# A change to a kernel

A Trainium2 kernel in raw Bass for eight cores. Each change is traced through the code before it is run; then its result is given, and at the end why.

## The inputs

The reference program's inputs, by name, type and shape, before any split over the cores:

~~~text
L0_attn_a_x: float32 [8, 2048, 1024]
L0_attn_a_Wq: float32 [1024, 1024]
L0_attn_a_Wk: float32 [1024, 1024]
L0_attn_a_Wv: float32 [1024, 1024]
L0_attn_b_norm1_w: float32 [1024]
L0_attn_b_Wq: float32 [1024, 1024]
L0_attn_b_Wk: float32 [1024, 1024]
L0_attn_b_Wv: float32 [1024, 1024]
L0_attn_b_beta_w: float32 [1024, 1]
L0_attn_b_beta_b: float32 [1]
L0_attn_b_Wo: float32 [1024, 1024]
L0_attn_b_alpha_logit: float32 [1024]
L0_attn_b_norm2_w: float32 [1024]
L0_attn_b_w_gate: float32 [1024, 2048]
L0_attn_b_w_up: float32 [1024, 2048]
L0_attn_b_w_down: float32 [2048, 1024]
L0_ffn_w_router: float32 [1024]
L0_ffn_W1: float32 [1024, 4096]
L0_ffn_b1: float32 [4096]
L0_ffn_W2: float32 [4096, 1024]
L0_ffn_b2: float32 [1024]
~~~

## The kernel

This version passes the check below. Parts that the changes do not touch are left out, as marked.

~~~python
import numpy as np
import ml_dtypes
from contextlib import ExitStack
import concourse.bass as bass
import concourse.mybir as mybir
from concourse.bass_utils import run_bass_kernel_spmd
F32 = mybir.dt.float32
BF16 = mybir.dt.bfloat16
I32 = mybir.dt.int32
AF = mybir.ActivationFunctionType
ALU = mybir.AluOpType
AX = mybir.AxisListType.X
BF = ml_dtypes.bfloat16
P = 128
B = 8
T = 2048
D = 1024
HID = 2048
FF = 4096
GAMMA = 0.96875
C2 = 256
NT = T // P
# ... lines 23 to 29 stand in the diff
HT = T // 2
def build_consts():
    c = {}
    c['ident16'] = np.eye(P, dtype=np.float32).astype(BF)
    c['ident32'] = np.eye(P, dtype=np.float32)
    c['ones32'] = np.ones((P, P), dtype=np.float32)
    jj = np.arange(P)[:, None]
    ii = np.arange(P)[None, :]
    c['mask_jle'] = (jj <= ii).astype(np.float32).astype(BF)
    c['mask_gt'] = (jj > ii).astype(np.float32).astype(BF)
    c['mask_jlt'] = (jj < ii).astype(np.float32).astype(BF)
    c['ones16'] = np.ones((P, 1), dtype=np.float32).astype(BF)
    tok = np.arange(P)[:, None] + P * np.arange(NT)[None, :]
    c['nlater'] = (T - 1 - tok).astype(np.float32)
    c['tokbig'] = (2 * T + tok).astype(np.float32)
    c['lane16'] = np.tile(np.arange(P, dtype=np.float32), (P, 1)).astype(BF)
    perm = np.zeros((P, 32), dtype=np.float32)
    perm[:, 0:8] = np.arange(8)
    perm[:, 8:15] = P * np.arange(1, 8)
    perm[:, 15:31] = P * np.arange(NT)
    perm[:, 31] = np.arange(P)
    c['perm'] = perm
# ... lines 52 to 58 stand in the diff
    [('ab_m_lst', 3)],
    [('a_wv1', 16), ('ab_xrl1', 64), ('ab_m_xadd', 64)],
    [('a_wq', 16), ('ab_vecs', 80), ('ab_wg0', 16)],
    [('a_wk', 16), ('ab_wv_ld', 16), ('ab_wu0', 16)],
# ... lines 63 to 71 left out
    [('a_ld2', 128), ('ab_bmm', 1), ('ab_m_gmm', 64)],
    [('a_ld3', 128), ('ab_bbv', 1), ('ab_m_umm', 64)],
    [('a_ld4', 128), ('ab_beta', 1), ('ab_m_pev', 64)],
    [('a_ld5', 128), ('ab_vmm', 32)],
# ... lines 76 to 83 stand in the diff
    [('a_qev', 16), ('ab_wos', 1)],
    [('a_stat', 32), ('ab_pmm', 64)],
    [('a_coef', 32), ('ab_pev', 64)],
    [('a_diag', 32), ('ab_invT', 4)],
    [('a_ymm', 32), ('ab_invTe', 4)],
    [('a_ysum', 16), ('ab_invA', 24)],
    [('a_ytr', 16), ('ab_invAe', 24)],
    [('a_yev', 16), ('ab_invC', 24)],
# ... lines 92 to 99 left out
    [('a_xlast', 32)],
# ... lines 101 to 197 left out
class Mem:
# ... lines 199 to 201 left out
    def sb(self, name, shape, dtype):
        return self.es.enter_context(self.nc.sbuf_tensor(name, list(shape), dtype))
    def ps(self, name, shape, dtype=F32):
        return self.es.enter_context(self.nc.psum_tensor(name, list(shape), dtype))
def build_nc():
# ... lines 207 to 212 stand in the diff
    cD = {}
    for nm, arr in consts.items():
        dt = BF16 if arr.dtype == BF else F32
        cD[nm] = nc.dram_tensor('c_' + nm, list(arr.shape), dt, kind='ExternalInput').ap()
    out = nc.dram_tensor('out', [T, D], F32, kind='ExternalOutput').ap()
    sel_dram = nc.dram_tensor('sel_dram', [T, SELW // 2], F32)
    y_dram = nc.dram_tensor('y_dram', [T, D], F32)
    upd_dram = nc.dram_tensor('upd_dram', [T // 2 + 1, D], F32)
    cD['zrow'] = nc.dram_tensor('c_zrow', [1, D], F32, kind='ExternalInput').ap()
# ... lines 222 to 230 stand in the diff
    for line in SIGNALS:
        h = b.es.enter_context(nc.semaphore(line[0][0]))
        base = 0
        for name, count in line:
            handles[name], bases[name], totals[name] = (h, base, count)
            base += count
    def sem(name):
        return handles[name]
    def at(name, count):
        return bases[name] + count
# ... lines 241 to 245 left out
    x_tok = b.sb('x_tok', (P, NT * D), F32)
    cS = {}
    for nm, arr in consts.items():
        dt = BF16 if arr.dtype == BF else F32
        cS[nm] = b.sb('cs_' + nm, arr.shape, dt)
# ... lines 251 to 258 left out
    idx_sel = b.sb('idx_sel', (P, 8), I32)
    w_sel = b.sb('w_sel', (P, 8), F32)
    fb1_s = b.sb('fb1_s', (P, FF // P), F32)
    mv = b.sb('a_mv', (P, 2 * B * NT), F32)
# ... lines 263 to 270 stand in the diff
    bn12 = mv[:, 0:12 * NT]
    ab_v8, ab_rec8, ab_sq8 = (dotw[:, k * 2 * NT:(k + 1) * 2 * NT] for k in range(3))
    m_rec, m_score, m_dot, m_a1, m_a2, m_red, m_nb, m_cum = (coef[:, k * NT:(k + 1) * NT] for k in range(8))
    arena = (nc.sbuf_base + 31) // 32 * 32
    def at_kib(name, shape, dtype, kib):
        return nc.alloc_sbuf_tensor_at(name, list(shape), dtype, offset=arena + int(kib * 1024))
# ... lines 277 to 294 left out
        at_.update(onehot=at_['sdg'], rowv=at_['sdg'] + 4, prm=at_['sdg'] + 5)
    MOD_SHAPE.update(onehot=((P, NT * P), BF16), rowv=((P, 16 * NT), BF16), prm=((P, 18 * NT), F32))
# ... lines 297 to 302 left out
    def stage_psum(name):
        es_ps = ExitStack()
        pa = [es_ps.enter_context(nc.psum_tensor(f'{name}_a{i}', [P, 512], F32)) for i in range(6)]
        pr = es_ps.enter_context(nc.psum_tensor(f'{name}_r', [P, 1024], F32))
        es_ps.close()
# ... lines 308 to 311 left out
    def center_router(v, r_bc):
        v.tensor_reduce(out=m_red[:, 0:1], in_=r_bc[:, :], axis=AX, op=ALU.add)
# ... lines 314 to 318 left out
    def router_dot_tile(v, inv, tt, i):
        ii = v.scalar_tensor_tensor(out=dot_scrs[inv][i % 2], in0=x_tok[:, tt * D:(tt + 1) * D], scalar=1.0, in1=r_bcs[inv][:, :],
# ... lines 321 to 324 left out
    def emit_attn_a():
# ... lines 326 to 329 left out
        x_last = at_kib('x_last', (P, 2 * D), F32, 48)
        ring = at_kib('ring', (P, 2 * NSLOT * D), F32, 48)
        wvd = at_kib('wvd', (P, D), F32, 32)
        s_fm = at_kib('s_fm', (P, 2 * T), F32, 32)
        decay = at_kib('decay', (P, T), F32, 100)
        wvs_bc = at_kib('wvs_bc', (P, D), F32, 112)
        ownln = at_kib('ownln', (P, D), BF16, 116)
# ... lines 337 to 350 stand in the diff
        mps = [es_ps.enter_context(nc.psum_tensor(f'mps{i}', [P, T], F32)) for i in range(2)]
        es_ps.close()
        y_fm3 = y_fm[:, :].rearrange('p (dt t) -> p dt t', dt=ND)
        def x_tile(n):
            slot = n % (2 * NSLOT)
            return ring[:, slot * D:(slot + 1) * D]
        def unit_of(n):
# ... lines 358 to 374 stand in the diff
            def load_unit(u):
                k = u % NSLOT
                s.dma_start(out=ring[:, 2 * k * D:2 * (k + 1) * D].rearrange('p (q d) -> p q d', q=2),
                            in_=x_all[2 * u:2 * u + 2, :, :].rearrange('q p d -> p q d')).then_inc(sem(f'a_ld{k}'), 16)
            load_unit(0)
            for h in range(4):
                s.dma_start(out=wv32[:, 2 * h * D:2 * (h + 1) * D].rearrange('p (k n) -> p k n', k=2),
                            in_=wD['aWv'].rearrange('(k p) n -> p k n', p=P)[:, 2 * h:2 * h + 2, :]).then_inc(sem(f'a_wv{h}'), 16)
            for u in range(1, NUNIT):
                if u >= NSLOT:
                    old = u - NSLOT
# ... lines 386 to 398 stand in the diff
            g.reg_mov(bc2_reg, T - 1)
            g.reg_mov(bcz_reg, T // 2)
            for nm in consts:
                g.dma_start(out=cS[nm][:, :], in_=cD[nm]).then_inc(sem('ld_c'), 16)
            g.wait_ge(sem('a_wvmm'), at('a_wvmm', 1))
            g.dma_start(out=wq16[:, :].rearrange('p (k n) -> p k n', k=ND),
                        in_=wD['aWq'].rearrange('(k p) n -> p k n', p=P)).then_inc(sem('a_wq'), 16)
            g.memset(half4[:, :], 0.5)
            g.drain()
            for gi in range(NGRP):
                tt = gi // 2
# ... lines 410 to 428 stand in the diff
                                in_=wD['aWk'].rearrange('(k p) n -> p k n', p=P)).then_inc(sem('a_wk'), 16)
            g.wait_ge(sem('a_ytr'), at('a_ytr', NT))
            g.dma_start(out=r_bcs[0][:, :], in_=wD['f_router'][0, :].partition_broadcast(P)).then_inc(sem('v0_ldr'), 16)
            g.dma_start(out=b2_bcs[0][:, :], in_=wD['fb2'][0, :].partition_broadcast(P)).then_inc(sem('v0_ldb2'), 16)
            g.dma_start(out=fb1_s[:, :], in_=wD['fb1']).then_inc(sem('ld_fb1'), 16)
            def state_product(c, side):
                tt = c + side * (NT // 2)
                sc = s_fm[:, (c % 2) * T:(c % 2 + 1) * T]
                g.tensor_tensor(out=x_tok[:, tt * D:(tt + 1) * D], in0=x_tok[:, tt * D:(tt + 1) * D],
                                in1=sc[:, side::2], op=ALU.mult).then_inc(sem('a_prod'), 1)
            def add_x(i):
                c, side = divmod(i, 2)
                tt = c + side * (NT // 2)
# ... lines 442 to 448 stand in the diff
                for side in range(2):
                    if c + side >= 2:
                        g.wait_ge(sem('a_dots'), at('a_dots', 2 * (c - 1) + side))
                    state_product(c, side)
                    add_x(2 * c + side)
# ... lines 454 to 456 left out
            g.dma_start(out=mod_buf[0]['w1'][:, :].rearrange('p (k n) -> p k n', k=ND),
                        in_=wD['fW1'].rearrange('(k p) n -> p k n', p=P)[:, :, 0:D]).then_inc(sem('v0_ldw1'), 16)
        @blk.scalar
        def attn_a_scalar(s):
            def stats(gi, between=None):
                js = [j for j in range(4) if j not in bn_tiles(gi)]
                s.drain()
                for q, j in enumerate(js):
                    n = tile_of(gi, j)
                    u = unit_of(n)
                    s.wait_ge(sem(f'a_ld{u % NSLOT}'), at(f'a_ld{u % NSLOT}', 16 * (u // NSLOT + 1)))
                    s.activation(out=scr_s[:, q * D:(q + 1) * D], in_=x_tile(n), func=AF.Identity, scale=-1.0 / D,
                                 accum_out=mv[:, 2 * n:2 * n + 1])
# ... lines 470 to 472 left out
                for q, j in enumerate(js):
                    n = tile_of(gi, j)
                    ii = s.activation(out=scr_s[:, q * D:(q + 1) * D], in_=x_tile(n), func=AF.Square,
                                      bias=mv[:, 2 * n:2 * n + 1], accum_out=mv[:, 2 * n + 1:2 * n + 2])
                ii.then_inc(sem('a_stat'), 1)
            def q_evict(tt):
                s.wait_ge(sem('a_qmm'), at('a_qmm', tt + 1))
                s.activation(out=x_tok[:, tt * D:(tt + 1) * D], in_=qps[:, :], func=AF.Identity, scale=32.0).then_inc(sem('a_qev'), 1)
# ... lines 481 to 485 left out
            for i in (*range(NT - 3), NT - 2, NT - 3, NT - 1):
                c, side = divmod(i, 2)
                tt = c + side * (NT // 2)
# ... lines 489 to 494 left out
                s.activation(out=scr_s[:, 0:D], in_=x_tok[:, tt * D:(tt + 1) * D], func=AF.Identity, scale=1.0 / (32.0 * D),
                             accum_out=ag2[:, 2 * tt:2 * tt + 1])
                s.drain()
                s.activation(out=scr_s[:, D:2 * D], in_=x_tok[:, tt * D:(tt + 1) * D], func=AF.Square, scale=-1.0 / 32.0,
                             bias=ag2[:, 2 * tt:2 * tt + 1], accum_out=ag2[:, 2 * tt + 1:2 * tt + 2]).then_inc(sem('a_tstat'), 1)
        @blk.tensor
        def attn_a_tensor(t):
            t.wait_ge(sem('ld_c'), at('ld_c', total('ld_c')))
            t.wait_ge(sem('a_wvdiag'), at('a_wvdiag', 1))
            for dt in range(ND):
                ii = t.matmul(qps[:, dt * P:(dt + 1) * P], lhsT=cS['ones32'][:, :], rhs=wvd[:, dt * P:(dt + 1) * P],
                              start=True, stop=True)
# ... lines 507 to 530 stand in the diff
                if tt == 0:
                    t.wait_ge(sem('a_wq'), at('a_wq', 16))
                    t.wait_ge(sem('a_coef'), at('a_coef', 1))
                else:
                    t.wait_ge(sem('a_qev'), at('a_qev', tt))
                t.wait_ge(sem('a_ownev'), at('a_ownev', tt + 1))
                for h in range(2):
                    for dt in range(ND):
                        ii = t.matmul(qps[:, h * 512:(h + 1) * 512], lhsT=ownfm[:, dt * P:(dt + 1) * P],
                                      rhs=wq16[:, dt * D + h * 512:dt * D + (h + 1) * 512],
                                      start=(dt == 0), stop=(dt == ND - 1))
# ... lines 542 to 561 stand in the diff
                        ii = t.matmul(mps[c % 2][:, nq * 512:(nq + 1) * 512], lhsT=wk16[:, dt * D + c * P:dt * D + (c + 1) * P],
                                      rhs=y_fm[:, dt * T + nq * 512:dt * T + (nq + 1) * 512],
                                      start=(dt == 0), stop=(dt == ND - 1))
                return ii
            own_project(NT - 1)
            y_transpose(NT - 1)
            t.wait_ge(sem('a_wk'), at('a_wk', 16))
            t.wait_ge(sem('a_yev'), at('a_yev', NT - 1))
            k_products(0, (0, 1)).then_inc(sem('a_mmm'), 1)
            k_products(0, (2,))
            t.wait_ge(sem('a_yev'), at('a_yev', NT))
            k_products(0, (3,)).then_inc(sem('a_mmm'), 1)
            t.wait_ge(sem('a_qev'), at('a_qev', NT))
# ... lines 575 to 580 left out
        def attn_a_vector(v):
            for dt in range(ND):
                if dt % 2 == 0:
                    v.wait_ge(sem(f'a_wv{dt // 2}'), at(f'a_wv{dt // 2}', 16))
                v.tensor_reduce(out=wvs_col[:, dt:dt + 1], in_=wv32[:, dt * D:(dt + 1) * D], axis=AX, op=ALU.add)
            def dots(gi, js):
                for j in js:
                    n = tile_of(gi, j)
                    u = unit_of(n)
                    v.wait_ge(sem(f'a_ld{u % NSLOT}'), at(f'a_ld{u % NSLOT}', 16 * (u // NSLOT + 1)))
                    v.scalar_tensor_tensor(out=scr_v[:, j % 2 * D:(j % 2 + 1) * D], in0=x_tile(n), scalar=1.0, in1=wvs_bc[:, :],
                                           op0=ALU.mult, op1=ALU.mult, accum_out=dotw[:, n:n + 1])
                    if j in bn_tiles(gi):
                        v.bn_stats(sbn[:, 12 * j:12 * j + 6], x_tile(n)[:, 0:512])
                        v.bn_stats(sbn[:, 12 * j + 6:12 * j + 12], x_tile(n)[:, 512:1024])
                v.drain()
            def bn_finish(gi):
                js = bn_tiles(gi)
                for j in js:
                    n = tile_of(gi, j)
                    v.bn_aggr(mv[:, 2 * n:2 * n + 2], sbn[:, 12 * j:12 * j + 12])
                v.drain()
                n0 = tile_of(gi, js[0])
                v.tensor_tensor(out=mv[:, 2 * n0:2 * n0 + 2 * len(js)], in0=mv[:, 2 * n0:2 * n0 + 2 * len(js)],
                                in1=cS['bn_scale'][:, 0:2 * len(js)], op=ALU.mult)
                v.drain()
            def coefs(gi):
                c0 = 4 * gi
                v.wait_ge(sem('a_stat'), at('a_stat', gi + 1))
                v.tensor_scalar(out=inv4[:, 0:4], in0=mv[:, 2 * c0 + 1:2 * c0 + 8:2], scalar1=D * 1e-05, scalar2=None, op0=ALU.add)
                v.drain()
                v.reciprocal(out=inv8[:, c0:c0 + 4], in_=inv4[:, 0:4])
# ... lines 613 to 639 stand in the diff
                else:
                    v.tensor_copy(y_fm3[:, :, tt * P:(tt + 1) * P], try3).then_inc(sem('a_yev'), 1)
            v.wait_ge(sem('ld_c'), at('ld_c', total('ld_c')))
            v.drain()
            for dt in range(ND):
                ii = v.tensor_scalar(out=wvd[:, dt * P:(dt + 1) * P], in0=cS['ident32'][:, :], scalar1=wvs_col[:, dt:dt + 1],
# ... lines 646 to 648 left out
            v.tensor_reduce(out=wvs_mean, in_=qps[:, :], axis=AX, op=ALU.add)
# ... lines 650 to 652 left out
            v.tensor_scalar(out=wvs_bc[:, :], in0=qps[:, :], scalar1=wvs_mean, scalar2=float(D), op0=ALU.add, op1=ALU.mult)
            v.drain()
            for tt in range(NT):
                dots(2 * tt, (0, 1))
# ... lines 657 to 672 stand in the diff
            own_evict(NT - 1)
            y_finish(NT - 1)
            y_evict(NT - 1)
            v.memset(decay[:, 0:2], 0.0)
            v.memset(decay[:, 2:HT + 2], GAMMA)
            v.drain()
            def router_dot(i):
                c, side = divmod(i, 2)
                tt = c + side * (NT // 2)
# ... lines 682 to 700 left out
            v.wait_ge(sem('a_xlast'), at('a_xlast', 32))
            for side in range(2):
                tt = ND - 1 + side * (NT // 2)
                v.tensor_tensor(out=x_tok[:, tt * D:(tt + 1) * D], in0=x_tok[:, tt * D:(tt + 1) * D],
                                in1=s_fm[:, T + side:2 * T:2], op=ALU.mult)
                v.drain()
                v.tensor_tensor(out=x_tok[:, tt * D:(tt + 1) * D], in0=x_tok[:, tt * D:(tt + 1) * D],
                                in1=x_last[:, side * D:(side + 1) * D], op=ALU.add).then_inc(sem('a_xsum'), 1)
# ... lines 709 to 713 left out
    def xn_block(s, tb):
# ... lines 715 to 720 left out
        for tt in range(4 * tb, 4 * tb + 4):
            s.activation(out=rows[:, tt % 4 * SELW:tt % 4 * SELW + D], in_=x_tok[:, tt * D:(tt + 1) * D], func=AF.Identity,
                         scale=st['rstd'][:, tt:tt + 1], bias=st['nmr'][:, tt:tt + 1]).then_inc(sem('v1_xn'), 1)
    def bn_tile_hook(v, tt):
        v.drain()
        v.bn_stats(bn12[:, 12 * tt:12 * tt + 6], x_tok[:, tt * D:tt * D + 512])
        v.bn_stats(bn12[:, 12 * tt + 6:12 * tt + 12], x_tok[:, tt * D + 512:(tt + 1) * D])
    bstat = inv8
# ... lines 729 to 751 left out
    def norm_stats(v, tt):
        v.wait_ge(sem(xin(tt)), at(xin(tt), total(xin(tt))))
        v.bn_stats(bn12[:, 12 * tt:12 * tt + 6], x_tok[:, tt * D:tt * D + 512])
        v.bn_stats(bn12[:, 12 * tt + 6:12 * tt + 12], x_tok[:, tt * D + 512:(tt + 1) * D])
    def norm_group_roots(v, g):
        lo, hi = NORM_GROUPS[g]
        n = hi - lo
        v.drain()
        for tt in range(lo, hi):
# ... lines 761 to 768 left out
        lo, hi = NORM_GROUPS[g]
# ... lines 770 to 772 left out
        lo, hi = NORM_GROUPS[g]
# ... lines 774 to 783 left out
    htr = [es_htr.enter_context(nc.psum_tensor(f'ab_ht{i}', [P, D], BF16)) for i in range(2)]
# ... lines 785 to 793 left out
    def h_evict(v, tt):
        v.wait_ge(sem('ab_htr'), at('ab_htr', tt + 1))
        sb, tl = divmod(tt, 4)
        v.tensor_tensor(out=h_fm[:, sb * 4096:(sb + 1) * 4096].rearrange('p (dt t) -> p dt t', dt=ND)[:, :, tl * P:(tl + 1) * P],
                        in0=htr[tt % 2][:, :].rearrange('p (dt t) -> p dt t', dt=ND),
                        in1=n1w.unsqueeze(2).to_broadcast([P, ND, P]), op=ALU.mult).then_inc(sem('ab_hev'), 1)
    def emit_mod(inv):
# ... lines 801 to 815 left out
        selv = sel_dram.ap()
# ... lines 817 to 824 left out
        es_ps = ExitStack()
        bc = es_ps.enter_context(nc.psum_tensor(V + 'bc', [P, T], F32))
        rk = es_ps.enter_context(nc.psum_tensor(V + 'rk', [P, 512], F32))
        selps = [es_ps.enter_context(nc.psum_tensor(V + f'selps{i}', [P, D], BF16)) for i in range(2)]
        pos = es_ps.enter_context(nc.psum_tensor(V + 'pos', [P, 512], F32))
        es_ps.close()
        es_ps = ExitStack()
        h1ps = [es_ps.enter_context(nc.psum_tensor(V + f'h1ps{i}', [P, 512], F32)) for i in range(4)]
        h2ps = [es_ps.enter_context(nc.psum_tensor(V + f'h2ps{i}', [P, 512], F32)) for i in range(4)]
        es_ps.close()
        @blk.gpsimd
        def mod_gpsimd(g):
# ... lines 837 to 839 left out
            for c in range(8):
                g.indirect_dma_start(out=sel32[:, c * SELW // 2:(c + 1) * SELW // 2], out_offset=None, in_=selv,
                                     in_offset=bass.IndirectOffsetOnAxis(idx_sel[:, c:c + 1], axis=0), bounds_check=bc2_reg,
                                     oob_is_err=True).then_inc(sem(V + f'gat{c}'), 16)
            g.dma_start(out=w2[:, :].rearrange('p (k n) -> p k n', k=ND),
                        in_=wD['fW2'].rearrange('(k p) n -> p k n', p=P)[:, 0:ND, :]).then_inc(sem(V + 'ldw2'), 16)
            for q in range(1, NQ4):
                g.wait_ge(sem(V + 'h1mm'), at(V + 'h1mm', up0[q]))
                g.dma_start(out=w1[:, :].rearrange('p (k n) -> p k n', k=ND),
                            in_=wD['fW1'].rearrange('(k p) n -> p k n', p=P)[:, :, q * D:(q + 1) * D]).then_inc(sem(V + 'ldw1'), 16)
                if inv == 0 and q == 3:
                    for h in range(2):
                        g.wait_ge(sem(V + 'h2mm'), at(V + 'h2mm', 40 + 8 * h))
                        g.dma_start(out=w2[:, :].rearrange('p (k n) -> p k n', k=ND)[:, :, h * 512:(h + 1) * 512],
                                    in_=wD['fW2'].rearrange('(k p) n -> p k n', p=P)[:, q * ND:(q + 1) * ND, h * 512:(h + 1) * 512]).then_inc(sem((V + 'ldw2', V + 'ldw2b')[h]), 16)
                else:
                    g.wait_ge(sem(V + 'h2mm'), at(V + 'h2mm', 16 * q))
                    g.dma_start(out=w2[:, :].rearrange('p (k n) -> p k n', k=ND),
                                in_=wD['fW2'].rearrange('(k p) n -> p k n', p=P)[:, q * ND:(q + 1) * ND, :]).then_inc(sem(V + 'ldw2'), 16)
                if inv == 0 and q == 1:
                    g.dma_start(out=bwk[:, :].rearrange('p (k n) -> p k n', k=ND), in_=wD['bWk'].rearrange('(k p) n -> p k n', p=P)).then_inc(sem('ab_wk_ld'), 16)
                    g.dma_start(out=n1w, in_=wD['b_n1']).then_inc(sem('ab_vecs'), 16)
                    g.dma_start(out=n2w, in_=wD['b_n2']).then_inc(sem('ab_vecs'), 16)
                    g.dma_start(out=alph, in_=wD['b_alpha']).then_inc(sem('ab_vecs'), 16)
                    g.dma_start(out=btw, in_=wD['b_betaw']).then_inc(sem('ab_vecs'), 16)
                    g.dma_start(out=swv_tmp[0:1, 0:1], in_=wD['b_betab']).then_inc(sem('ab_vecs'), 16)
                if inv == 0 and q == 2:
                    g.wait_ge(sem(V + 'h2ev'), at(V + 'h2ev', 16))
                    g.dma_start(out=bwv[:, :].rearrange('p (k n) -> p k n', k=ND), in_=wD['bWv'].rearrange('(k p) n -> p k n', p=P)).then_inc(sem('ab_wv_ld'), 16)
            if inv == 0:
                g.wait_ge(sem('zrow'), at('zrow', 16))
                g.wait_ge(sem(V + 'gidx'), at(V + 'gidx', 1))
                for tt in range(NT):
# ... lines 873 to 877 left out
                    g.indirect_dma_start(out=x_tok[:, tt * D:(tt + 1) * D], out_offset=None, in_=upd_dram.ap()[0:1 + P * min(tt + 1, 8), :],
                                         in_offset=bass.IndirectOffsetOnAxis(idx_add[:, tt:tt + 1], axis=0), bounds_check=bcz_reg,
                                         oob_is_err=True, compute_op=ALU.add).then_inc(sem(xin(tt)), 16)
            else:
                g.wait_ge(sem(V + 'xst'), at(V + 'xst', 64))
                for rt in range(8):
                    g.wait_ge(sem(V + 'h2ev'), at(V + 'h2ev', 48 + 2 * rt + 2))
                    g.indirect_dma_start(out=out, out_offset=bass.IndirectOffsetOnAxis(idx_sel[:, rt:rt + 1], axis=0),
# ... lines 886 to 889 left out
        def mod_sync(s):
# ... lines 891 to 896 left out
            if inv == 0:
                for rt in range(8):
# ... lines 899 to 901 left out
                    s.dma_start(out=upd_dram.ap()[1 + rt * P:1 + (rt + 1) * P, :], in_=acc[:, rt * D:(rt + 1) * D]).then_inc(sem(V + f'upd{rt % 2}'), 16)
            else:
                dv = out.rearrange('(tt p) d -> p tt d', p=P)
                xv = x_tok[:, :].rearrange('p (tt d) -> p tt d', tt=NT)
# ... lines 906 to 911 left out
        def mod_vector(v):
# ... lines 913 to 930 left out
            def score_diag(g):
                v.tensor_tensor(out=sdg[:, g * 512:(g + 1) * 512].rearrange('p (q t) -> p q t', q=4),
                                in0=cS['ident32'][:, :].unsqueeze(1).to_broadcast([P, 4, P]),
                                in1=m_score[:, 4 * g:4 * g + 4].unsqueeze(2).to_broadcast([P, 4, P]), op=ALU.mult).then_inc(sem(V + 'sdiag'), 1)
# ... lines 935 to 961 left out
            def rank_finish():
                v.drain()
                if inv == 0:
# ... lines 965 to 968 left out
                    v.tensor_reduce(out=m_red[:, :], in_=rk[:, 0:256].rearrange('p (j i) -> p i j', j=NT), axis=AX, op=ALU.add)
                else:
# ... lines 971 to 974 left out
                    v.tensor_reduce(out=m_nb[:, :], in_=rk[:, 0:256].rearrange('p (j i) -> p i j', j=NT), axis=AX, op=ALU.add)
# ... lines 976 to 983 left out
            def token_rows():
# ... lines 985 to 989 left out
                v.tensor_tensor(out=prm_ge.rearrange('p (t k) -> p t k', t=NT), in0=prm_pos.unsqueeze(2).to_broadcast([P, NT, 7]),
                                in1=perm[:, 8:15].unsqueeze(1).to_broadcast([P, NT, 7]), op=ALU.is_ge)
                v.drain()
                v.tensor_reduce(out=prm_col, in_=prm_ge.rearrange('p (t k) -> p t k', t=NT), axis=AX, op=ALU.add)
                v.drain()
                v.scalar_tensor_tensor(out=prm_lane, in0=prm_col, scalar=-float(P), in1=prm_pos, op0=ALU.mult, op1=ALU.add)
                v.tensor_tensor(out=prm_oh.rearrange('p (t k) -> p t k', t=NT), in0=prm_col.unsqueeze(2).to_broadcast([P, NT, 8]),
                                in1=perm[:, 0:8].unsqueeze(1).to_broadcast([P, NT, 8]), op=ALU.is_equal)
                v.drain()
                v.tensor_scalar(out=val_p, in0=prm_oh, scalar1=perm[:, 31:32], scalar2=None, op0=ALU.mult)
                v.tensor_tensor(out=val_t.rearrange('p (t k) -> p t k', t=NT), in0=prm_oh.rearrange('p (t k) -> p t k', t=NT),
                                in1=perm[:, 15:31].unsqueeze(2).to_broadcast([P, NT, 8]), op=ALU.mult)
# ... lines 1002 to 1018 left out
            else:
                v.tensor_tensor(out=sdg[:, 0:512].rearrange('p (q t) -> p q t', q=4),
                                in0=cS['ident32'][:, :].unsqueeze(1).to_broadcast([P, 4, P]),
                                in1=m_score[:, NT - 4:NT].unsqueeze(2).to_broadcast([P, 4, P]), op=ALU.mult).then_inc(sem(V + 'sdiag'), 1)
# ... lines 1023 to 1062 left out
        def mod_scalar(s):
# ... lines 1064 to 1073 left out
            for tt in range(NT if inv == 0 else 0):
                s.activation(out=xn[:, tt * SELW:tt * SELW + D], in_=x_tok[:, tt * D:(tt + 1) * D], func=AF.Identity,
# ... lines 1076 to 1211 left out
    es_mtr.enter_context(nc.psum_tensor('ab_mpad', [P, T], F32))
# ... lines 1213 to 1216 left out
        for tt in range(lo, hi):
# ... lines 1218 to 1242 left out
    def m_evict(v, tt):
        v.wait_ge(sem('ab_m_htr'), at('ab_m_htr', tt + 1))
        sb, tl = divmod(tt, 4)
        v.tensor_tensor(out=xfm16[:, sb * 4096:(sb + 1) * 4096].rearrange('p (dt t) -> p dt t', dt=ND)[:, :, tl * P:(tl + 1) * P],
                        in0=mtr[tt % 2][:, :].rearrange('p (dt t) -> p dt t', dt=ND),
                        in1=n2w.unsqueeze(2).to_broadcast([P, ND, P]), op=ALU.mult).then_inc(sem('ab_m_hev'), 1)
    def emit_attnb():
# ... lines 1250 to 1269 left out
        es_ps = ExitStack()
        bank = [es_ps.enter_context(nc.psum_tensor(f'ab_bank{i}', [P, 512], F32)) for i in range(8)]
        es_ps.close()
        es_ps = ExitStack()
# ... lines 1274 to 1282 left out
        def fm_sb(buf, sb, dt, lo=0, hi=512):
# ... lines 1284 to 1331 left out
        def attn_b_gpsimd(g):
            g.wait_ge(sem(V + 'hem'), at(V + 'hem', 4))
            g.wait_ge(sem(V + 'xst0'), at(V + 'xst0', 16))
            g.dma_start(out=bwo.rearrange('p (k n) -> p k n', k=ND), in_=wD['bWo'].rearrange('(k p) n -> p k n', p=P)).then_inc(sem(V + 'wo_ld'), 16)
            g.wait_ge(sem(V + 'hem'), at(V + 'hem', 8))
            g.wait_ge(sem(V + 'xst1'), at(V + 'xst1', 16))
            g.dma_start(out=bwq.rearrange('p (k n) -> p k n', k=ND), in_=wD['bWq'].rearrange('(k p) n -> p k n', p=P)).then_inc(sem(V + 'wq_ld'), 16)
        @blk.sync
        def attn_b_sync(s):
# ... lines 1341 to 1348 left out
            for i in range(NT):
# ... lines 1350 to 1356 left out
                s.dma_start(out=x_tok[:, i * D:(i + 1) * D], in_=y_dram[i * P:(i + 1) * P, :]).then_inc(sem(V + f'xrl{i % 4}'), 16)
        @blk.vector
        def attn_b_vector(v):
# ... lines 1360 to 1425 left out
            for g, kind, lev in INV:
                cols = slice(g * 512, (g + 1) * 512)
                k = 6 * g + lev
                if kind == 'T':
                    v.wait_ge(sem(V + 'invT'), at(V + 'invT', g + 1))
                    v.tensor_copy(inv_pt, bank0h[:, :])
                    v.tensor_tensor(out=inv_mt[:, cols].rearrange('p (q t) -> p q t', q=4), in0=bank0h[:, :].rearrange('p (q t) -> p q t', q=4),
                                    in1=cS['ident16'][:, :].unsqueeze(1).to_broadcast([P, 4, P]), op=ALU.add).then_inc(sem(V + 'invTe'), 1)
# ... lines 1434 to 1604 left out
        def attn_b_tensor(t):
# ... lines 1606 to 1676 left out
            def inv_piece(g, kind, lev):
                k = 6 * g + lev
                blk4 = [slice((4 * g + q) * P, (4 * g + q + 1) * P) for q in range(4)]
                pt4 = [slice(q * P, (q + 1) * P) for q in range(4)]
# ... lines 1681 to 1725 left out
            def s_tile(kind, h, c):
                side = side_of(kind, h, c)
                hi = SROWS if kind == 's' else SROWS + 4
                lo = first_of(hi - 1)
                t.wait_ge(sem(V + f'tev{side}'), at(V + f'tev{side}', tile_no(kind, h, c)))
# ... lines 1731 to 1734 left out
                dst = (bankG, bankQ)[side]
# ... lines 1736 to 1740 left out
                ii.then_inc(sem(V + f'tmm{side}'), 1)
# ... lines 1742 to 1748 left out
            def w_first(i):
                I, il = divmod(i, 4)
                for h in range(2):
                    if i >= 2:
                        t.wait_ge(sem(V + f'uev{h}'), at(V + f'uev{h}', i - 1))
                    if i >= SROWS:
                        if i in BLOCKS and h == 0:
                            for side in range(2):
                                t.wait_ge(sem(V + f'tev{side}'), at(V + f'tev{side}', tile_no(state_of(i), 1, ND - 2 + side) + 1))
# ... lines 1758 to 1829 left out
    def emit_mlp():
# ... lines 1831 to 1834 left out
        def mlp_vector(v):
            for tt in range(14, NT):
                m_evict(v, tt)
            def tile_stats(tt):
                v.drain()
                v.bn_stats(bn12[:, 12 * tt:12 * tt + 6], x_tok[:, tt * D:tt * D + 512])
                v.bn_stats(bn12[:, 12 * tt + 6:12 * tt + 12], x_tok[:, tt * D + 512:(tt + 1) * D])
# ... lines 1842 to 1846 left out
            def block_scores(tb):
# ... lines 1848 to 1857 left out
                v.tensor_tensor(out=rank_bc[:, 12 * P:T].rearrange('p (q t) -> p q t', q=4),
                                in0=cS['ident32'][:, :].unsqueeze(1).to_broadcast([P, 4, P]),
                                in1=m_score[:, lo:hi].unsqueeze(2).to_broadcast([P, 4, P]), op=ALU.mult).then_inc(sem(V + 'm_sdiag'), 1)
# ... lines 1861 to 1872 left out
            for fh in range(2):
                for tb in range(NTB):
# ... lines 1875 to 1884 left out
                    for ttl in range(4):
# ... lines 1886 to 1888 left out
                        for nh in range(2):
                            v.wait_ge(sem(V + 'm_dmm'), at(V + 'm_dmm', 8 * gidx + 2 * ttl + nh + 1))
                            v.drain()
                            xh = x_tok[:, tt * D + nh * 512:tt * D + (nh + 1) * 512]
# ... lines 1893 to 1907 left out
        def mlp_scalar(s):
# ... lines 1909 to 1928 left out
            for tt in range(NT - 4, NT - 1):
                xt, mean, var = x_tok[:, tt * D:(tt + 1) * D], ag2[:, 2 * tt:2 * tt + 1], ag2[:, 2 * tt + 1:2 * tt + 2]
# ... lines 1931 to 1985 left out
        def mlp_gpsimd(g):
            def load_gate(fh):
                g.dma_start(out=wg_buf[:, :].rearrange('p (k n) -> p k n', k=ND), in_=wD['b_gate'].rearrange('(k p) n -> p k n', p=P)[:, :, fh * D:(fh + 1) * D]).then_inc(sem(V + f'wg{fh}'), 16)
            def load_up(fh):
                g.dma_start(out=wu_buf[:, :].rearrange('p (k n) -> p k n', k=ND), in_=wD['b_up'].rearrange('(k p) n -> p k n', p=P)[:, :, fh * D:(fh + 1) * D]).then_inc(sem(V + f'wu{fh}'), 16)
            def load_down(fh):
                g.dma_start(out=wd_buf[:, :].rearrange('p (k n) -> p k n', k=ND), in_=wD['b_down'].rearrange('(k p) n -> p k n', p=P)[:, fh * ND:(fh + 1) * ND, :]).then_inc(sem(V + f'wd{fh}'), 16)
# ... lines 1993 to 1998 left out
            g.dma_start(out=r_bcs[1][:, :], in_=wD['f_router'][0, :].partition_broadcast(P)).then_inc(sem('v1_ldr'), 16)
            load_down(0)
            g.wait_ge(sem(V + 'm_ms'), at(V + 'm_ms', 5))
            g.tensor_tensor(out=ab_rstd[:, NT - 1:NT], in0=ab_ms[:, NT - 1:NT], in1=half1[:, 0:1], op=ALU.pow).then_inc(sem(V + 'm_pow'), 1)
            g.dma_start(out=mod_buf[1]['w1'][:, :].rearrange('p (k n) -> p k n', k=ND),
                        in_=wD['fW1'].rearrange('(k p) n -> p k n', p=P)[:, :, 0:D]).then_inc(sem('v1_ldw1'), 16)
            fill_rows(g, 1)
            for tt in range(NT):
# ... lines 2007 to 2017 left out
                g.dma_start(out=x_tok[:, tt * D:(tt + 1) * D], in_=y_dram[tt * P:(tt + 1) * P, :],
                            accum_op=ALU.add).then_inc(sem(V + f'pk{tt % 4}'), 16)
            for tb in range(NTB - 1):
                g.wait_ge(sem(V + 'm_rec'), at(V + 'm_rec', tb + 1))
                g.tensor_tensor(out=st['rstd'][:, 4 * tb:4 * tb + 4], in0=m_rec[:, 4 * tb:4 * tb + 4], in1=half1[:, :],
                                op=ALU.pow).then_inc(sem(V + 'm_root'), 1)
            g.wait_ge(sem(V + 'm_dmm'), at(V + 'm_dmm', total(V + 'm_dmm')))
            g.dma_start(out=b2_bcs[1][:, :], in_=wD['fb2'][0, :].partition_broadcast(P)).then_inc(sem('v1_ldb2'), 16)
# ... lines 2026 to 2029 left out
def kernel(L0_attn_a_x, L0_attn_a_Wq, L0_attn_a_Wk, L0_attn_a_Wv, L0_attn_b_norm1_w, L0_attn_b_Wq, L0_attn_b_Wk, L0_attn_b_Wv, L0_attn_b_beta_w, L0_attn_b_beta_b, L0_attn_b_Wo, L0_attn_b_alpha_logit, L0_attn_b_norm2_w, L0_attn_b_w_gate, L0_attn_b_w_up, L0_attn_b_w_down, L0_ffn_w_router, L0_ffn_W1, L0_ffn_b1, L0_ffn_W2, L0_ffn_b2):
    x = np.ascontiguousarray(np.asarray(L0_attn_a_x, dtype=np.float32))
    consts = build_consts()
# ... lines 2033 to 2035 left out
    common = {'aWq': np.ascontiguousarray(L0_attn_a_Wq, dtype=np.float32), 'aWk': np.ascontiguousarray(L0_attn_a_Wk, dtype=np.float32), 'aWv': np.ascontiguousarray(L0_attn_a_Wv, dtype=np.float32), 'f_router': np.ascontiguousarray(L0_ffn_w_router, dtype=np.float32).reshape(1, D), 'fW1': np.ascontiguousarray(L0_ffn_W1, dtype=np.float32), 'fb1': np.ascontiguousarray(np.asarray(L0_ffn_b1, dtype=np.float32).reshape(FF // P, P).T), 'fW2': np.ascontiguousarray(L0_ffn_W2, dtype=np.float32), 'fb2': np.ascontiguousarray(L0_ffn_b2, dtype=np.float32).reshape(1, D), 'b_n1': np.ascontiguousarray(np.asarray(L0_attn_b_norm1_w, dtype=np.float32).reshape(D // P, P).T), 'bWq': np.ascontiguousarray(L0_attn_b_Wq, dtype=np.float32), 'bWk': np.ascontiguousarray(L0_attn_b_Wk, dtype=np.float32), 'bWv': np.ascontiguousarray(L0_attn_b_Wv, dtype=np.float32), 'b_betaw': np.ascontiguousarray(np.asarray(L0_attn_b_beta_w, dtype=np.float32).reshape(D // P, P).T), 'b_betab': np.ascontiguousarray(L0_attn_b_beta_b, dtype=np.float32).reshape(1, 1), 'bWo': np.ascontiguousarray(L0_attn_b_Wo, dtype=np.float32), 'b_alpha': np.ascontiguousarray(np.asarray(L0_attn_b_alpha_logit, dtype=np.float32).reshape(D // P, P).T), 'b_n2': np.ascontiguousarray(np.asarray(L0_attn_b_norm2_w, dtype=np.float32).reshape(D // P, P).T), 'b_gate': np.ascontiguousarray(L0_attn_b_w_gate, dtype=np.float32), 'b_up': np.ascontiguousarray(L0_attn_b_w_up, dtype=np.float32), 'b_down': np.ascontiguousarray(L0_attn_b_w_down, dtype=np.float32)}
    for nm, arr in consts.items():
        common['c_' + nm] = np.ascontiguousarray(arr)
    common['c_zrow'] = np.zeros((1, D), dtype=np.float32)
# ... lines 2040 to 2049 stand in the diff
~~~

## The check

Each version is built for the chip and then run in the instruction-level simulator with its race detector on. The run must end, and the outputs must be finite and agree with the reference within bounds. A version can fail by a data race, a semaphore race, a deadlock, NaN or inf, wrong values, a read of memory that it has not written, or a refusal by the build. The simulator fills memory that was never written with NaN and refuses most reads of bytes that still belong to an earlier tile.

## Change 1, to the kernel above

~~~diff
--- before.py
+++ after.py
@@ -23,7 +23,8 @@
 ND = D // P
 NDC = T // C2
 SELW = D + 32
-HB = P // 2
+QB = 4
+QT = P // QB
 NGRP = 2 * NT
 NUNIT = 4 * NT
 NSLOT = 8
@@ -52,7 +53,7 @@
     c['eps_ln'] = np.full((P, 1), 1e-05, dtype=np.float32)
     c['eps_rms'] = np.full((P, 1), 1e-06, dtype=np.float32)
     c['bn_scale'] = np.tile(np.array([-1.0, D], dtype=np.float32), (P, 2))
-    c['stack64'] = np.tile(np.eye(HB, dtype=np.float32), (2, 1))
+    c['sum32'] = np.tile(np.eye(QT, dtype=np.float32), (QB, 1))
     return c
 SIGNALS = [
     [('a_wv0', 16), ('ab_xrl0', 64), ('ab_m_dmm', 64)],
@@ -76,8 +77,7 @@
     [('a_ld6', 128), ('ab_vscan', 32)],
     [('ab_vcast', 32)],
     [('a_ld7', 128), ('ab_kmm', 32)],
-    [('a_ownln', 16), ('ab_kev', 32)],
-    [('a_orst', 16)],
+    [('a_ownln', 32), ('ab_kev', 32)],
     [('a_owntr', 16), ('ab_dgmm', 4)],
     [('a_ownev', 16), ('ab_ssv', 1)],
     [('a_qmm', 16), ('ab_P0', 4)],
@@ -207,6 +207,7 @@
     consts = build_consts()
     nc = bass.Bass('TRN2', target_bir_lowering=False)
     x_all = nc.dram_tensor('x_all', [B * NT, P, D], F32, kind='ExternalInput').ap()
+    x_own = nc.dram_tensor('x_own', [T, D], F32, kind='ExternalInput').ap()
     wD = {}
     for nm, shape in [('aWq', [D, D]), ('aWk', [D, D]), ('aWv', [D, D]), ('f_router', [1, D]), ('fW1', [D, FF]), ('fb1', [P, FF // P]), ('fW2', [FF, D]), ('fb2', [1, D]), ('b_n1', [P, D // P]), ('bWq', [D, D]), ('bWk', [D, D]), ('bWv', [D, D]), ('b_betaw', [P, D // P]), ('b_betab', [1, 1]), ('bWo', [D, D]), ('b_alpha', [P, D // P]), ('b_n2', [P, D // P]), ('b_gate', [D, HID]), ('b_up', [D, HID]), ('b_down', [HID, D])]:
         wD[nm] = nc.dram_tensor(nm, shape, F32, kind='ExternalInput').ap()
@@ -222,9 +223,9 @@
     es = ExitStack()
     with es:
         b = Mem(nc, es)
-        emit(b, consts, cD, wD, x_all, out, sel_dram, upd_dram, y_dram)
+        emit(b, consts, cD, wD, x_all, x_own, out, sel_dram, upd_dram, y_dram)
     return nc
-def emit(b, consts, cD, wD, x_all, out, sel_dram, upd_dram, y_dram):
+def emit(b, consts, cD, wD, x_all, x_own, out, sel_dram, upd_dram, y_dram):
     nc = b.nc
     blk = b.es.enter_context(nc.Block())
     handles, bases, totals = ({}, {}, {})
@@ -263,8 +264,8 @@
     dotw = b.sb('a_dotw', (P, B * NT), F32)
     coef = b.sb('a_coef', (P, B * NT), F32)
     inv4 = b.sb('a_inv4', (P, 4), F32)
-    orst = b.sb('a_orst', (P, NT), F32)
-    half4 = b.sb('a_half4', (P, 1), F32)
+    orst = b.sb('a_orst', (P, QB * NT), F32)
+    half4 = b.sb('a_half4', (P, QB), F32)
     onmr = b.sb('a_onmr', (P, NT), F32)
     inv8 = b.sb('a_inv8', (P, B * NT), F32)
     sbn = b.sb('a_sbn', (P, 24), F32)
@@ -337,14 +338,15 @@
         ownfm = at_kib('ownfm', (P, D), BF16, 118)
         y16 = at_kib('y16', (P, D), BF16, 120)
         scr_v = at_kib('scr_v', (P, 2 * D), BF16, 122)
-        wsum = at_kib('wsum', (P, 2 * P + 6 * HB), F32, 126)
-        scr_s = at_kib('scr_s', (P, 4 * D), BF16, 128.5)
+        wsum = at_kib('wsum', (P, B * QT), F32, 126)
+        scr_s = at_kib('scr_s', (P, 4 * D), BF16, 128)
         wvs_col = yag[:, 0:ND]
         wvs_mean = yag[:, ND:ND + 1]
         es_ps = ExitStack()
-        yps = [es_ps.enter_context(nc.psum_tensor(f'yps{i}', [P, D], F32)) for i in range(2)]
+        yps = es_ps.enter_context(nc.psum_tensor('yps', [P, D], F32))
         qps = es_ps.enter_context(nc.psum_tensor('qps', [P, D], F32))
-        turn = es_ps.enter_context(nc.psum_tensor('turn', [P, D], BF16))
+        own_turn = es_ps.enter_context(nc.psum_tensor('own_turn', [P, D], BF16))
+        y_turn = es_ps.enter_context(nc.psum_tensor('y_turn', [P, D], BF16))
         mps_sum = es_ps.enter_context(nc.psum_tensor('mean_sum', [P, 512], F32))
         es_ps.close()
         es_ps = ExitStack()
@@ -358,17 +360,12 @@
             return n // 2
         def tile_of(gi, j):
             return 4 * gi + j
-        def whole(gi, j):
-            return gi % 2 == 0 and j < 2
-        def lanes_of(gi, j):
-            return slice(0, P) if whole(gi, j) else slice(j % 2 * HB, (j % 2 + 1) * HB)
         def wsum_of(gi, j):
-            lo = P * j if whole(gi, j) else 2 * P + HB * (j - 2 if gi % 2 == 0 else j + 2)
-            return wsum[:, lo:lo + (P if whole(gi, j) else HB)]
+            return wsum[:, (gi % 2 * 4 + j) * QT:(gi % 2 * 4 + j + 1) * QT]
         def bn_tiles(gi):
             if gi % 2 == 0:
                 return ()
-            return (0, 1) if gi // 2 % 4 == 3 else (0,)
+            return (0,)
         @blk.sync
         def attn_a_sync(s):
             s.dma_start(out=upd_dram.ap()[0:1, :], in_=cD['zrow']).then_inc(sem('zrow'), 16)
@@ -386,13 +383,13 @@
                     tt, g = old // 4, old % 4 // 2
                     s.wait_ge(sem('a_ymm'), at('a_ymm', 2 * tt + g + 1))
                     if g == 0:
-                        s.wait_ge(sem('a_ownln'), at('a_ownln', tt + 1))
+                        s.wait_ge(sem('a_ownln'), at('a_ownln', 2 * tt + old % 2 + 1))
                 load_unit(u)
             s.wait_ge(sem('a_ymm'), at('a_ymm', 2 * (NT - 2) + 1))
-            s.wait_ge(sem('a_ownln'), at('a_ownln', NT - 1))
+            s.wait_ge(sem('a_ownln'), at('a_ownln', 2 * (NT - 1)))
             for side in range(2):
                 tt = ND - 1 + side * (NT // 2)
-                s.dma_start(out=x_last[:, side * D:(side + 1) * D], in_=x_all[B * tt, :, :]).then_inc(sem('a_xlast'), 16)
+                s.dma_start(out=x_last[:, side * D:(side + 1) * D], in_=x_own[tt * P:(tt + 1) * P, :]).then_inc(sem('a_xlast'), 16)
         @blk.gpsimd
         def attn_a_gpsimd(g):
             g.reg_mov(bc_reg, T // 2 - 1)
@@ -410,19 +407,22 @@
                 g.wait_ge(sem('a_coef'), at('a_coef', gi + 1))
                 if gi >= 2:
                     g.wait_ge(sem('a_ymm'), at('a_ymm', gi - 1))
+                w0 = gi % 2 * 4 * QT
+                g.tensor_tensor(out=wsum[:, w0:w0 + 4 * QT].rearrange('p (j t) -> p j t', j=4),
+                                in0=cS['sum32'][:, :].unsqueeze(1).to_broadcast([P, 4, QT]),
+                                in1=coef[:, 4 * gi:4 * gi + 4].unsqueeze(2).to_broadcast([P, 4, QT]), op=ALU.mult).then_inc(sem('a_diag'), 1)
                 if gi % 2 == 0:
-                    g.tensor_tensor(out=wsum[:, 0:2 * P].rearrange('p (j t) -> p j t', j=2),
-                                    in0=cS['ident32'][:, :].unsqueeze(1).to_broadcast([P, 2, P]),
-                                    in1=coef[:, 4 * gi:4 * gi + 2].unsqueeze(2).to_broadcast([P, 2, P]), op=ALU.mult)
-                strips = 2 if gi % 2 == 0 else 4
-                w0 = 2 * P if gi % 2 == 0 else 2 * P + 2 * HB
-                g.tensor_tensor(out=wsum[:, w0:w0 + strips * HB].rearrange('p (j t) -> p j t', j=strips),
-                                in0=cS['stack64'][:, :].unsqueeze(1).to_broadcast([P, strips, HB]),
-                                in1=coef[:, 4 * gi + 4 - strips:4 * gi + 4].unsqueeze(2).to_broadcast([P, strips, HB]),
-                                op=ALU.mult).then_inc(sem('a_diag'), 1)
-                if gi % 2 == 0:
-                    g.tensor_tensor(out=orst[:, tt:tt + 1], in0=inv8[:, 4 * gi:4 * gi + 1], in1=half4[:, :],
-                                    op=ALU.pow).then_inc(sem('a_orst'), 1)
+                    g.tensor_tensor(out=orst[:, QB * tt:QB * (tt + 1)], in0=inv8[:, 4 * gi:4 * gi + 4], in1=half4[:, :], op=ALU.pow)
+                    g.drain()
+                    if tt >= 1:
+                        g.wait_ge(sem('a_owntr'), at('a_owntr', tt))
+                    for j in range(QB):
+                        lanes, n = slice(QT * j, QT * (j + 1)), tile_of(gi, j)
+                        ii = g.tensor_scalar(out=ownln[lanes, :], in0=x_tile(n)[lanes, :], scalar1=mv[lanes, 2 * n:2 * n + 1],
+                                             scalar2=orst[lanes, QB * tt + j:QB * tt + j + 1], op0=ALU.add, op1=ALU.mult)
+                        if j % 2 == 1:
+                            ii.then_inc(sem('a_ownln'), 1)
+                        g.drain()
                 if gi == NGRP - 2:
                     g.wait_ge(sem('a_ymm'), at('a_ymm', 2 * (NT - 2) + 2))
                     g.dma_start(out=wk16[:, :].rearrange('p (k n) -> p k n', k=ND),
@@ -442,7 +442,7 @@
                 g.wait_ge(sem('a_prod'), at('a_prod', i + 1))
                 if i >= 4:
                     g.wait_ge(sem(f'a_xadd{i % 4}'), at(f'a_xadd{i % 4}', 16 * (i // 4)))
-                g.dma_start(out=x_tok[:, tt * D:(tt + 1) * D], in_=x_all[B * tt, :, :],
+                g.dma_start(out=x_tok[:, tt * D:(tt + 1) * D], in_=x_own[tt * P:(tt + 1) * P, :],
                             accum_op=ALU.add).then_inc(sem(f'a_xadd{i % 4}'), 16)
             for c in range(ND - 1):
                 g.wait_ge(sem('a_scan'), at('a_scan', 2 * c + 2))
@@ -507,24 +507,24 @@
             ii.then_inc(sem('a_wvmm'), 1)
             def y_rows(gi):
                 tt, g = gi // 2, gi % 2
-                if g == 0 and tt >= 2:
-                    t.wait_ge(sem('a_ysum'), at('a_ysum', tt - 1))
+                if g == 0 and tt >= 1:
+                    t.wait_ge(sem('a_ysum'), at('a_ysum', tt))
                 t.wait_ge(sem('a_diag'), at('a_diag', gi + 1))
                 for h in range(2):
                     for j in range(4):
-                        t.matmul(yps[tt % 2][lanes_of(gi, j), h * 512:(h + 1) * 512], lhsT=wsum_of(gi, j),
-                                 rhs=x_tile(tile_of(gi, j))[:, h * 512:(h + 1) * 512], start=(g == 0 and j == 0), stop=(g == 1 and j >= 2))
+                        t.matmul(yps[QT * j:QT * (j + 1), h * 512:(h + 1) * 512], lhsT=wsum_of(gi, j),
+                                 rhs=x_tile(tile_of(gi, j))[:, h * 512:(h + 1) * 512], start=(g == 0), stop=(g == 1))
                 for j in range(4):
                     n = tile_of(gi, j)
-                    ii = t.matmul(mps_sum[lanes_of(gi, j), tt % 2:tt % 2 + 1], lhsT=wsum_of(gi, j),
-                                  rhs=mv[:, 2 * n:2 * n + 1], start=(g == 0 and j == 0), stop=(g == 1 and j >= 2))
+                    ii = t.matmul(mps_sum[QT * j:QT * (j + 1), tt % 2:tt % 2 + 1], lhsT=wsum_of(gi, j),
+                                  rhs=mv[:, 2 * n:2 * n + 1], start=(g == 0), stop=(g == 1))
                 ii.then_inc(sem('a_ymm'), 1)
             def own_transpose(tt):
-                t.wait_ge(sem('a_ownln'), at('a_ownln', tt + 1))
+                t.wait_ge(sem('a_ownln'), at('a_ownln', 2 * tt + 2))
                 if tt >= 1:
-                    t.wait_ge(sem('a_yev'), at('a_yev', tt))
+                    t.wait_ge(sem('a_ownev'), at('a_ownev', tt))
                 for dt in range(ND):
-                    ii = t.transpose(out=turn[:, dt * P:(dt + 1) * P], in_=ownln[:, dt * P:(dt + 1) * P],
+                    ii = t.transpose(out=own_turn[:, dt * P:(dt + 1) * P], in_=ownln[:, dt * P:(dt + 1) * P],
                                      identity=cS['ident16'][:, :])
                 ii.then_inc(sem('a_owntr'), 1)
             def own_project(tt):
@@ -542,20 +542,21 @@
                 ii.then_inc(sem('a_qmm'), 1)
             def y_transpose(tt):
                 t.wait_ge(sem('a_ysum'), at('a_ysum', tt + 1))
-                t.wait_ge(sem('a_ownev'), at('a_ownev', tt + 1))
+                if tt >= 1:
+                    t.wait_ge(sem('a_yev'), at('a_yev', tt))
                 for dt in range(ND):
-                    ii = t.transpose(out=turn[:, dt * P:(dt + 1) * P], in_=y16[:, dt * P:(dt + 1) * P],
+                    ii = t.transpose(out=y_turn[:, dt * P:(dt + 1) * P], in_=y16[:, dt * P:(dt + 1) * P],
                                      identity=cS['ident16'][:, :])
                 ii.then_inc(sem('a_ytr'), 1)
             y_rows(0)
             for tt in range(1, NT):
+                y_rows(2 * tt - 1)
                 own_transpose(tt - 1)
-                y_rows(2 * tt - 1)
-                own_project(tt - 1)
                 y_transpose(tt - 1)
                 y_rows(2 * tt)
+                own_project(tt - 1)
+            y_rows(2 * NT - 1)
             own_transpose(NT - 1)
-            y_rows(2 * NT - 1)
             def k_products(c, nqs):
                 for nq in nqs:
                     for dt in range(ND):
@@ -613,27 +614,20 @@
                 v.drain()
                 v.tensor_tensor(out=coef[:, c0:c0 + 4], in0=dotw[:, c0:c0 + 4], in1=inv8[:, c0:c0 + 4],
                                 op=ALU.mult).then_inc(sem('a_coef'), 1)
-            def own_norm(tt):
-                n = tile_of(2 * tt, 0)
-                v.wait_ge(sem('a_orst'), at('a_orst', tt + 1))
-                if tt >= 1:
-                    v.wait_ge(sem('a_owntr'), at('a_owntr', tt))
-                v.tensor_scalar(out=ownln[:, :], in0=x_tile(n), scalar1=mv[:, 2 * n:2 * n + 1], scalar2=orst[:, tt:tt + 1],
-                                op0=ALU.add, op1=ALU.mult).then_inc(sem('a_ownln'), 1)
             def own_evict(tt):
                 v.wait_ge(sem('a_owntr'), at('a_owntr', tt + 1))
                 if tt >= 1:
                     v.wait_ge(sem('a_qmm'), at('a_qmm', tt))
-                v.tensor_copy(ownfm[:, :], turn[:, :]).then_inc(sem('a_ownev'), 1)
+                v.tensor_copy(ownfm[:, :], own_turn[:, :]).then_inc(sem('a_ownev'), 1)
             def y_finish(tt):
                 v.wait_ge(sem('a_ymm'), at('a_ymm', 2 * tt + 2))
                 if tt >= 1:
                     v.wait_ge(sem('a_ytr'), at('a_ytr', tt))
-                v.tensor_scalar(out=y16[:, :], in0=yps[tt % 2][:, :], scalar1=mps_sum[:, tt % 2:tt % 2 + 1], scalar2=None,
+                v.tensor_scalar(out=y16[:, :], in0=yps[:, :], scalar1=mps_sum[:, tt % 2:tt % 2 + 1], scalar2=None,
                                 op0=ALU.add).then_inc(sem('a_ysum'), 1)
             def y_evict(tt):
                 v.wait_ge(sem('a_ytr'), at('a_ytr', tt + 1))
-                try3 = turn[:, :].rearrange('p (dt t) -> p dt t', dt=ND)
+                try3 = y_turn[:, :].rearrange('p (dt t) -> p dt t', dt=ND)
                 if tt == 0:
                     v.tensor_copy(y_fm3[:, :, 0:1], try3[:, :, 1:2])
                     v.tensor_copy(y_fm3[:, :, 1:P], try3[:, :, 1:P]).then_inc(sem('a_yev'), 1)
@@ -657,16 +651,14 @@
                 if tt >= 1:
                     coefs(2 * tt - 1)
                 dots(2 * tt, (2, 3))
+                dots(2 * tt + 1, (0, 1))
+                if tt >= 1:
+                    y_finish(tt - 1)
+                bn_finish(2 * tt + 1)
+                coefs(2 * tt)
                 if tt >= 1:
                     own_evict(tt - 1)
-                dots(2 * tt + 1, (0,))
-                coefs(2 * tt)
-                if tt >= 1:
-                    y_finish(tt - 1)
-                dots(2 * tt + 1, (1, 2))
-                bn_finish(2 * tt + 1)
-                own_norm(tt)
-                dots(2 * tt + 1, (3,))
+                dots(2 * tt + 1, (2, 3))
                 if tt >= 1:
                     y_evict(tt - 1)
             coefs(2 * NT - 1)
@@ -2040,10 +2032,12 @@
     in_maps = []
     for c in range(B):
         m = dict(common)
-        own = x[c].reshape(NT, 1, P, D)
-        rest = np.concatenate([x[:c], x[c + 1:]]).reshape(B - 1, NT, P, D).transpose(1, 0, 2, 3)
-        halves = rest[:, 1:].reshape(NT, 3, 2, 2, HB, D).transpose(0, 1, 3, 2, 4, 5).reshape(NT, 6, P, D)
-        m['x_all'] = np.ascontiguousarray(np.concatenate([own, rest[:, :1], halves], axis=1)).reshape(B * NT, P, D)
+        own = x[c].reshape(NT, QB, QT, D)
+        rest = np.concatenate([x[:c], x[c + 1:]]).reshape(B - 1, NT, QB, QT, D)
+        first = np.stack([np.stack([own[:, j] if q == j else rest[q - (q > j), :, j] for q in range(QB)], axis=1) for j in range(QB)], axis=1)
+        second = rest[QB - 1:].transpose(1, 2, 0, 3, 4)
+        m['x_all'] = np.ascontiguousarray(np.stack([first, second], axis=1)).reshape(B * NT, P, D)
+        m['x_own'] = x[c]
         in_maps.append(m)
     res = run_bass_kernel_spmd(nc, in_maps, core_ids=list(range(B)))
     return np.stack([np.asarray(res.results[c]['out']) for c in range(B)], axis=0)
~~~

### Trace

1. The hunks, in order.
 - Constants: `HB` goes; `QB = 4` and `QT = 32` come. `stack64` becomes `sum32`, [128, 32].
 - Signals: `a_ownln` total becomes 32; `a_orst` is removed.
 - `x_own` input is added and passed to `emit`.
 - `orst` becomes [P, 64], `half4` [P, 4].
 - `wsum` becomes [P, 256] F32 at 126 KiB; `scr_s` moves to 128 KiB.
 - PSUM: `yps` is one [P, D] F32 tensor instead of two; `turn` splits into `own_turn` and `y_turn`.
 - `wsum_of` and `bn_tiles` change; `whole` and `lanes_of` go.
 - Sync: slot-reuse waits on `a_ownln`; `x_last` is read from `x_own`.
 - GpSimd: one `wsum` product per group, and the own normalisation in four 32-lane pieces. `add_x` reads `x_own`.
 - Tensor: `y_rows`, `own_transpose`, `y_transpose` and the loop order.
 - Vector: `own_norm` goes; loop order and operands change.
 - Host: the `x_all` layout, and `x_own`.

2. Host layout. `own` is (16, 4, 32, 1024) and `rest` (7, 16, 4, 32, 1024). Do the tiles hold each row once? `first` for j=1 takes rest[0], own, rest[1], rest[2] over q=0..3, so the own block j sits on lanes 32j to 32j+31. `second` takes rest[3:], four batches, as (16, 4, 4, 32, 1024). Stacked, they give 16 * 2 * 4 = 128 tiles. Tile j of both groups holds token block j of four batches, which matches outputs at partitions 32j through `sum32`. This closes.

3. Space. `wsum` is 256 * 4 = 1 KiB, ending at 127; `scr_s` is 4 * 1024 * 2 = 8 KiB, 128 to 136, where it formerly ended at 136.5. No overlap arises with `scr_v` (122 to 126).

4. Accumulation flags. Does `start=(g == 0)` for all four j clear another group? Each j writes 32 partitions at 32j, one quadrant. The Trainium skill's PSUM page states that `first_mm` clears the bank only on the quadrants written, so the pieces are independent, and g=1 adds. In `mps_sum`, the start for column tt%2 clears bits of the other column, but that group is already complete and its data remains. Closed.

5. `yps` reuse. With one buffer, can y_rows(2) overwrite before the read? It waits `a_ysum` >= 1, which y_finish(0) increments after reading `yps` and `mps_sum`. For tt=15 it waits 15, from y_finish(14). Closed.

6. GpSimd normalisation. At tt=0: `pow` over 4 columns of `inv8`, drain, then four `tensor_scalar` on SBUF lanes. `inv8` and `mv` are complete before `a_coef`: `coefs` waits `a_stat` for `mv`, and drains after its reciprocal writes `inv8`. Increments occur at j=1 and j=3, giving 2 per tt and 32 in total. At tt=1 it waits `a_owntr` 1 before overwriting `ownln`. Sync for old=0 waits `a_ownln` 1, for old=1 it waits 2; those units hold tiles 0,1 and 2,3, matching the increment positions. The new operands are SBUF only, as GpSimd needs. The `wsum` half gi%2 is rewritten after `a_ymm` gi-1, which is y_rows(gi-2). Closed.

7. Is there a cycle? At tt=1 Vector runs coefs(1), so GpSimd can issue diag 2, then Tensor runs y_rows(1), then y_finish(0) proceeds. own_transpose(0) needs `a_ownln` 2, issued before GpSimd's gi=1. y_transpose(0) needs `a_ysum` 1. y_rows(2) needs coefs(2), which Vector reaches before own_evict(0). own_project(0) needs `a_ownev` 1. At tt=15, own_evict(14) waits `a_qmm` 14 from own_project(13), issued after y_rows(28), whose coefs(28) ran in the previous trip. No cycle appears.

8. Separate turns. own_transpose(tt) waits `a_ownev` tt, and y_transpose(tt) waits `a_yev` tt; each turn is one 2 KiB bank and is read only by Vector under those counts. Closed.

9. PSUM placement against the later stage. The old order was `yps0` banks 0-1, `yps1` 2-3, `qps` 4-5, `turn` 6, mean 7. The new order is `yps` 0-1, `qps` 2-3, `own_turn` 4, `y_turn` 5, mean 6. After `es_ps.close()`, `mps` takes two [P, 2048] F32 tensors, 4 banks each, all 8 banks: `mps[0]` is 0-3. So `qps` moved from under `mps[1]` to under `mps[0]`. If the stack grew downward instead, `yps` and `qps` would still be the four banks of `mps[0]`.

10. What orders the last read of `qps` against the writes to `mps[0]`? Tensor runs `own_project(NT - 1)`, which writes `qps` and raises `a_qmm` to 16, then `y_transpose(NT - 1)`. It then waits `a_wk` 16 and `a_yev` 15, runs `k_products(0, (0, 1))` into banks 0-1, and `k_products(0, (2,))` into columns 1024 to 1535, bank 2. Next it waits `a_yev` 16 and writes bank 3. Only afterwards comes `t.wait_ge(sem('a_qev'), at('a_qev', NT))`.

11. The reader is Scalar's `q_evict(15)`: it waits `a_qmm` 16 and reads `qps[:, :]`, banks 2 and 3, then raises `a_qev` to 16. Could another wait imply it? own_project(15) waited only `a_qev` 15, which is q_evict(14). `a_yev` comes from Vector's y_evict; own_evict(15) waits `a_owntr` 16 and `a_qmm` 15, and y_finish(15) waits `a_ymm` and `a_ytr`; none of these waits on Scalar's q_evict(15). `a_wk` is a DMA issued after `a_ymm` 30. y_transpose(15) waits `a_ysum` 16 and `a_yev` 15, again Vector. No path exists, so Tensor's write to bank 2 and Scalar's read of it are unordered.

12. Banks 0-1 under `mps[0]` are safe, because `a_ysum` 16 was waited. Under the old layout bank 2 was `yps1`, released by that same wait, and `a_qev` NT came before `mps[1]`; the late wait suited that layout.

13. Weighing. Data layout, counts and cycles hold. The unordered pair follows from program text on every schedule, even though 16 matmuls before bank 2 may let the eviction finish in time and leave values right. A race detector judges the missing order, so a data race on bank 2, and likewise bank 3, is forecast, at the end of the first stage's projection.

Verdict before the run: it fails with a data race (chance of passing: 6 in 100).

### Result

The version failed with a data race.

~~~text
PsumBankConflict: PSUM bank conflict (core 0): PE WRITE(mps0) and the earlier Activation READ(qps) both use PSUM bank 2, partitions 0-31, and nothing orders them: the earlier instruction is Activation instruction #240 and engine PE is only synchronized with Activation instructions through #239.
Prior Instruction I-1067 : ACT Activation out=[dt.float32@x_tok_set+15360:[[16384, 128], [1, 1024]]] in=[dt.float32@qps_set:[[1024, 128], [1, 1024]], 0, 32, 0] func=ActivationFunctionType.Identity  update:S[a_qev]++1
Current Instruction I-2201 :  PE Matmult out=[dt.float32@mps0_set+1024:[[2048, 128], [1, 512]]] in=[dt.bfloat16@y_fm_87_set+1024:[[16384, 128], [1, 512]], dt.bfloat16@wk16_89_set:[[8192, 128], [1, 128]]] start_tensor_calc=True stop_tensor_calc=False tile_size=(128, 128) tile_position=(0, 0) 
~~~

## Trying a fix

Steps 9 to 12 found it: the message's Activation #240 is `q_evict(15)` reading `qps`, and the PE write at `mps0` element 1024 is `k_products(0, (2,))` in bank 2. The wait for `a_qev` 16 must precede that write, which also covers bank 3.

~~~diff
--- before.py
+++ after.py
@@ -570,8 +570,8 @@
             t.wait_ge(sem('a_yev'), at('a_yev', NT - 1))
             k_products(0, (0, 1)).then_inc(sem('a_mmm'), 1)
+            t.wait_ge(sem('a_qev'), at('a_qev', NT))
             k_products(0, (2,))
             t.wait_ge(sem('a_yev'), at('a_yev', NT))
             k_products(0, (3,)).then_inc(sem('a_mmm'), 1)
-            t.wait_ge(sem('a_qev'), at('a_qev', NT))
             for c in range(1, ND):
                 if c >= 2:
~~~

The moved wait orders both banks of `qps` before their reuse and still precedes all of `mps[1]`. A deadlock would need `q_evict(15)` to depend on a later Tensor signal, but the failing run had already recorded that read when quarter 2 was written, and the first `a_mmm` increment keeps its place. No count or space total changes. The remaining risk is a fault in later stages that the first report hid. Chance of passing: 90 in 100.

The patched version passed the check.

The run confirms the order and the absence of a deadlock in the simulator; the patched version was not run on a chip. The patch cures the fault on banks 2 and 3. It gives up the overlap of Scalar's last eviction with quarters 2 and 3 of `mps[0]`, while quarters 0 and 1 still run before the wait. That `mps[1]` is written only after it is likely, because those lines are left out.

## Why change 1 failed

The Trainium skill's PSUM page gives the deciding rule: accesses of two engines to one bank and quadrant must be ordered.

Before the change, bank 2 held `yps1`, released by `a_ysum` 16, and bank 3 its other half. `qps` lay in banks 4-5 under `mps[1]`, so the late wait for `a_qev` was enough.

By the same page, an overlap on a chip raises `PSUM_COLLISION` and mostly returns wrong data to the reader. Whether the timing overlaps was not run.

The trace in hindsight. The forecast was right. Steps 9 to 11 decided it and hold.

Step 9 assumed that the allocation starts at bank 0, which the reported bank bears out. Step 11 named `q_evict(15)` as the reader while Scalar's calling loop is left out; the offset into `x_tok`, 15 tiles of 1024, bears that out.

The conflict on bank 3 follows from the same code but is not in the message shown.

To carry over. When a change adds, drops or reorders PSUM tensors whose banks a later stage reuses, map old and new tensors to banks again. Then check that the later stage's first access to each bank and quadrant is ordered, by a wait or a chain of waits, after every earlier access of another engine to the tensor now under it.
